# A change to a kernel

A Trainium2 kernel in raw Bass. Each change is traced through the code before it is run; then its result is given, and at the end why.

## The inputs

The reference program's inputs, by name, type and shape:

~~~text
x: float32 [4, 512, 512]
itok_BxS_13_99985: int32 [4, 512]
ctx_2048: float32 [4, 512, 512]
mask_Bx1xS2_ff0: float32 [4, 1, 512]
L0_attn_Wl: float32 [512, 640]
L0_attn_bl: float32 [640]
L0_attn_Wr: float32 [512, 640]
L0_attn_br: float32 [640]
L0_attn_conv_w: float32 [4, 1, 640]
L0_attn_conv_b: float32 [640]
L0_attn_Wa: float32 [640, 640]
L0_attn_ba: float32 [640]
L0_attn_Wi: float32 [640, 640]
L0_attn_bi: float32 [640]
L0_attn_lam: float32 [640]
L0_attn_Wo: float32 [640, 512]
L0_attn_bo: float32 [512]
L0_ffn_router_w: float32 [64, 512]
L0_ffn_router_bias: float32 [64]
L0_ffn_gate_w: float32 [64, 128, 512]
L0_ffn_up_w: float32 [64, 128, 512]
L0_ffn_down_w: float32 [64, 512, 128]
L0_ffn_sh_gate_w: float32 [2, 512, 512]
L0_ffn_sh_up_w: float32 [2, 512, 512]
L0_ffn_sh_down_w: float32 [2, 512, 512]
L1_attn_Wq: float32 [512, 512]
L1_attn_Wk: float32 [512, 512]
L1_attn_Wv: float32 [512, 512]
L1_attn_Wo: float32 [512, 512]
L1_ffn_ln1_w: float32 [512]
L1_ffn_ln2_w: float32 [512]
L1_ffn_kv_d_w: float32 [512, 128]
L1_ffn_q_d_w: float32 [512, 128]
L1_ffn_k_u_w: float32 [128, 256]
L1_ffn_v_u_w: float32 [128, 512]
L1_ffn_q_u_w: float32 [128, 256]
L1_ffn_rope_k_w: float32 [512, 256]
L1_ffn_rope_q_w: float32 [128, 256]
L1_ffn_o_w: float32 [512, 512]
L1_ffn_sh_gate: float32 [512, 256]
L1_ffn_sh_up: float32 [512, 256]
L1_ffn_sh_down: float32 [256, 512]
L1_ffn_r_gate: float32 [7, 512, 256]
L1_ffn_r_up: float32 [7, 512, 256]
L1_ffn_r_down: float32 [7, 256, 512]
L1_ffn_router_w: float32 [512, 7]
L1_ffn_router_b: float32 [7]
~~~

## The kernel

This version passes the check below. Parts that the changes do not touch are left out, as marked.

~~~python
from contextlib import ExitStack, contextmanager
import numpy as np
import concourse.bass as bass
from concourse import mybir
P = 128
B, S, D = 4, 512, 512
TOKENS = B * S
TILES = TOKENS // P
KD = D // P
HID = 640
KH = HID // P
EPS = 1e-5
# ... lines 13 to 20 left out
class Steps:
    def __init__(self, engine, semaphore):
        self.engine, self.semaphore, self.n = engine, semaphore, 0
# ... lines 24 to 27 left out
    def restart(self):
        self.engine.sem_clear(self.semaphore)
        self.n = 0
# ... lines 31 to 45 left out
def rglru_layer(nc, d, x1):
    with stage_of(nc) as ctx:
        def sb(name, shape, dt=F32):
            return ctx.enter_context(nc.sbuf_tensor("A_" + name, shape, dt))
        def sem(name):
            return stage_semaphore(nc, ctx, "A_" + name)
# ... lines 52 to 111 left out
        def _(act):
# ... lines 113 to 124 left out
            def one_pass(b, more):
                for m in range(KH):
                    act.wait_ge(tile_done, b * N + (L + m + 1))
                    if m == 0:
                        act.wait_ge(z_ready, b * KH)
                    nc.scalar.activation(left[:, m, :], ps[:, (L + m) % 8, :], ACT.Gelu_apprx_tanh,
                                         bias=col(vec, "bl", m)).then_inc(act_took, 1)
                for m in range(KH):
                    act.wait_ge(tile_done, b * N + (A_ + m + 1))
                    nc.scalar.activation(a[:, m, :], ps[:, (A_ + m) % 8, :], ACT.Sigmoid,
                                         bias=col(vec, "ba", m)).then_inc(act_took, 1)
                for m in range(KH):
                    act.wait_ge(act_took, b * (3 * KH) + (KH + m + 1))
                    nc.scalar.activation(a[:, m, :], a[:, m, :], ACT.Tanh, scale=rate[:, m:m + 1]).then_inc(a_ready, 1)
                for m in range(KH):
                    act.wait_ge(tile_done, b * N + (I_ + m + 1))
                    nc.scalar.activation(gate_i[:, m, :], ps[:, (I_ + m) % 8, :], ACT.Tanh, scale=0.5,
                                         bias=half_b[:, m:m + 1]).then_inc(act_took, 1)
                for m in range(KH):
                    act.wait_ge(var_ready, b * KH + (m + 1))
                    nc.scalar.activation(beta[:, m, :], beta[:, m, :], ACT.Sqrt).then_inc(beta_ready, 1)
                if more:
                    right(b + 1)
            right(0)
            with act.Fori(0, B - 1) as b:
                one_pass(b, True)
            one_pass(B - 1, False)
        @block.tensor
        def _(pe):
# ... lines 154 to 167 left out
            def one_pass(b, more):
                for m in range(KH):
                    if m + 1 < KH:
                        pe.wait_ge(r_ready, b * KH + (m + 2))
                    else:
                        pe.wait_ge(dve_took, b * 4)
                    product(L + m, wl, m, xT, KD)
                pe.wait_ge(conv_done, b * KH + KH)
                for m in range(KH):
                    if A_ + m >= 8:
                        pe.wait_ge(act_took, b * (3 * KH) + (A_ + m - 8 + 1))
                    product(A_ + m, wa, m, u, KH)
                for m in range(KH):
                    pe.wait_ge(act_took, b * (3 * KH) + (I_ + m - 8 + 1))
                    product(I_ + m, wi, m, u, KH)
                if more:
                    right(b + 1)
                for t in range(4):
                    pe.wait_ge(act_took, b * (3 * KH) + min(O_ + t - 8 + 1, 3 * KH))
                    if t == 3 and more:
                        pe.wait_ge(r_ready, b * KH + (KH + 1))
                    for k in range(KH):
                        if t == 0:
                            pe.wait_ge(z_ready, b * KH + (k + 1))
                        last = nc.tensor.matmul(ps[:, (O_ + t) % 8, :], h[:, k, t * P:(t + 1) * P], wo[:, k, :],
                                                start=(k == 0), stop=(k == KH - 1))
                    last.then_inc(tile_done, 1)
# ... lines 195 to 197 left out
            with pe.Fori(0, B - 1) as b:
                one_pass(b, True)
            one_pass(B - 1, False)
        @block.vector
        def _(dve):
# ... lines 203 to 221 left out
            steps.restart()
# ... lines 223 to 234 left out
            def one_pass(b, more):
                for m in range(KH):
                    dve.wait_ge(a_ready, b * KH + (m + 1))
                    steps.after(nc.vector.tensor_scalar(beta[:, m, :], a[:, m, :], 1.0, None, ALU.add))
                    steps.after(nc.vector.reciprocal(h[:, m, :], beta[:, m, :]))
                    steps.after(nc.vector.tensor_tensor(beta[:, m, :], a[:, m, :], h[:, m, :], ALU.mult))
                    steps.after(nc.vector.tensor_scalar(a[:, m, :], h[:, m, :], 2.0, 1.0, ALU.mult, ALU.subtract))
                    steps.after(nc.vector.tensor_tensor(beta[:, m, :], beta[:, m, :], h[:, m, :], ALU.mult))
                    nc.vector.tensor_scalar(beta[:, m, :], beta[:, m, :], 0.25e-12, None,
                                            ALU.max).then_inc(var_ready, 1)
                for m in range(KH):
                    dve.wait_ge(act_took, b * (3 * KH) + (2 * KH + m + 1))
                    steps.after(nc.vector.scalar_tensor_tensor(out=gate_i[:, m, :], in0=gate_i[:, m, :], scalar=1.0,
                                                               in1=u[:, m, :], op0=ALU.add, op1=ALU.mult))
                    dve.wait_ge(beta_ready, b * KH + (m + 1))
                    steps.after(nc.vector.tensor_tensor(gate_i[:, m, :], gate_i[:, m, :], beta[:, m, :], ALU.mult))
                    steps.after(nc.vector.tensor_tensor_scan(h[:, m, :], a[:, m, :], gate_i[:, m, :], 0.0,
                                                             ALU.mult, ALU.add))
                    nc.vector.tensor_tensor(h[:, m, :], h[:, m, :], left[:, m, :], ALU.mult).then_inc(z_ready, 1)
                if more:
                    convolve(b + 1)
                dve.wait_ge(bias_added, b + 1)
                dve.wait_ge(out_done, b * 16)
                for t in range(4):
                    dve.wait_ge(tile_done, b * N + (OC + t + 1))
                    nc.vector.tensor_tensor(xrow[:, t, :], ps[:, (O_ + t) % 8, :], xrow[:, t, :],
                                            ALU.add).then_inc(dve_took, 1)
                    dve.wait_ge(dve_took, b * 4 + (t + 1))
                    steps.after(nc.vector.bn_stats(stats[:, t, :], xrow[:, t, :]))
                    steps.after(nc.vector.bn_aggr(mv[:, t, :], stats[:, t, :]))
                nc.vector.tensor_scalar(mv[:, :, 1], mv[:, :, 1], EPS, None, ALU.add).then_inc(vars_done, 1)
                dve.wait_ge(rstd_done, b + 1)
                for t in range(4):
                    nc.vector.tensor_scalar(y[:, t, :], xrow[:, t, :], mv[:, t, 0:1], rstd[:, t:t + 1],
                                            ALU.subtract, ALU.mult).then_inc(x1_ready, 1)
                steps.restart()
            convolve(0)
            steps.restart()
            with dve.Fori(0, B - 1) as b:
                one_pass(b, True)
            one_pass(B - 1, False)
# ... lines 276 to 279 left out
def tokenid_expert_layer(nc, d, x1, x2):
    with stage_of(nc) as ctx:
        def sb(name, shape, dt=F32):
            return ctx.enter_context(nc.sbuf_tensor("B_" + name, shape, dt))
        def sem(name):
            return stage_semaphore(nc, ctx, "B_" + name)
        E, T = EXPERTS_B, TILES
        w = sb("w", [P, E, KD, D])
        ident, before, ones = sb("ident", [P, P]), sb("before", [P, P]), sb("ones", [P, P])
# ... lines 289 to 348 left out
        def _(pool):
# ... lines 350 to 379 left out
            def step(i, c, n):
# ... lines 381 to 386 left out
                if c % 2:
                    steps.restart()
            gather(0, 0, 0)
            gather(0, 1, 1)
            steps.restart()
# ... lines 392 to 462 left out
        def _(dve):
# ... lines 464 to 506 left out
            steps.restart()
# ... lines 508 to 534 left out
            def step(i, c, n):
# ... lines 536 to 542 left out
                if c % 2:
                    steps.restart()
# ... lines 545 to 549 left out
def collect(nc, name, slots, shares, choices, acc, slot_rows, out_rows):
    with ExitStack() as ctx:
# ... lines 552 to 574 left out
        def _(pool):
# ... lines 576 to 588 left out
            steps.restart()
            with pool.Fori(0, TILES // AHEAD - 1) as i:
# ... lines 591 to 594 left out
                steps.restart()
# ... lines 596 to 598 left out
        def _(dve):
            steps = Steps(dve, dve_step)
            with dve.Fori(0, TILES // AHEAD) as i:
# ... lines 602 to 628 left out
                steps.restart()
# ... lines 630 to 636 left out
def moe_layer(nc, d, x2, x3):
    with stage_of(nc) as ctx:
        def sb(name, shape, dt=F32):
            return ctx.enter_context(nc.sbuf_tensor("C_" + name, shape, dt))
        def sem(name):
            return stage_semaphore(nc, ctx, "C_" + name)
        def sems(name, n=2):
            return [sem(f"{name}{j}") for j in range(n)]
        ident, before, ones = sb("ident", [P, P]), sb("before", [P, P], BF16), sb("ones", [P, P], BF16)
# ... lines 646 to 665 left out
        with ExitStack() as inner:
# ... lines 667 to 713 left out
            def _(pool):
# ... lines 715 to 720 left out
                steps.restart()
                with pool.Fori(0, PASSES) as i:
# ... lines 723 to 732 left out
                    steps.restart()
# ... lines 734 to 774 left out
            def _(dve):
# ... lines 776 to 780 left out
                steps.restart()
                per_choice = [P, K_C, GROUP, E_C]
                with dve.Fori(0, PASSES) as i:
# ... lines 784 to 834 left out
                    steps.restart()
        with ExitStack() as inner:
# ... lines 837 to 861 left out
            def _(pool):
# ... lines 863 to 870 left out
                steps.restart()
                with pool.Fori(0, PAIRS // 2 - 1) as i:
# ... lines 873 to 875 left out
                    steps.restart()
# ... lines 877 to 992 left out
            def _(dve):
                steps = Steps(dve, dve_step)
                with dve.Fori(0, ROUNDS // SHARED) as g:
# ... lines 996 to 1028 left out
                    steps.restart()
        early.close()
        collect(nc, "C4_", slot_all, weight_all, K_C, acc, slot_rows, x3)
HEADS, DK = 32, 16
GROUPS = 8
Q_RUNS, K_RUNS = ((0, 0, 3), (3, 0, 2), (5, 0, 1)), ((0, 0, 3), (3, 1, 2), (5, 2, 1))
STACK = 6 * DK
def window_attention_layer(nc, d, x3, x4):
    with stage_of(nc) as ctx:
        def sb(name, shape, dt=F32):
            return ctx.enter_context(nc.sbuf_tensor("D_" + name, shape, dt))
        def sem(name):
            return stage_semaphore(nc, ctx, "D_" + name)
# ... lines 1042 to 1050 left out
        q_stack, k_stack = sb("q_stack", [STACK + 3, HEADS, S], BF16), sb("k_stack", [STACK + 3, HEADS, S], BF16)
        v = sb("v", [P, 4, HEADS, DK])
        v_now = [sb(f"v_now{a}", [P, 4, 4, P // 4]) for a in (0, 1)]
        pv = [sb(f"pv{a}", [P, S]) for a in (0, 1)]
        neg_max = sb("neg_max", [P, HEADS, 4])
        m_hi, m_mid, m_lo, m_rest = (sb(n, [P, P], t) for n, t in (("m_hi", BF16), ("m_mid", BF16), ("m_lo", BF16), ("m_rest", F32)))
        probs = [sb(f"probs{a}", [P, 4, 4, 256]) for a in (0, 1)]
        rden = [sb(f"rden{a}", [P, 4, 4]) for a in (0, 1)]
        o = sb("o", [P, 4, D])
        oT = [sb(f"oT{j}", [P, KD, P]) for j in (0, 1)]
        y = sb("y", [P, 4, D])
        stats, mv, rstd, power = sb("stats", [P, 6]), sb("mv", [P, 4, 2]), sb("rstd", [P, 4]), sb("power", [P, 1])
        ps = ctx.enter_context(nc.psum_tensor("D_ps", [P, 8, 512], F32))
        parts_dram = nc.dram_tensor("qk_parts", (2 * KD, 3, P, S), BF16).ap()
        consts_in, w_in, x_in, stored, m_stacked = (sem(n) for n in ("consts_in", "w_in", "x_in", "stored", "m_stacked"))
        y_in, ident_in, wq_in = sem("y_in"), sem("ident_in"), sem("wq_in")
        parted, stacked = [sem(f"parted{j}") for j in (0, 1)], [sem(f"stacked{c}") for c in range(KD)]
        (ready, xT_in_psum, xT_ready, qk_ready, hi_ready, rest_ready, mid_ready, lo_ready, v_in_psum, v_ready,
         scores_ready, max_ready, mT_ready, m_hi_ready, m_rest_ready, m_mid_ready, m_lo_ready) = (sem(n) for n in (
            "ready", "xT_in_psum", "xT_ready", "qk_ready", "hi_ready", "rest_ready", "mid_ready", "lo_ready",
            "v_in_psum", "v_ready", "scores_ready", "max_ready", "mT_ready", "m_hi_ready", "m_rest_ready",
            "m_mid_ready", "m_lo_ready"))
        scoresT_ready, exp_ready, oT_in_psum, oT_ready, out_ready, summed, var_ready, rstd_ready, y_ready = (
            sem(n) for n in ("scoresT_ready", "exp_ready", "oT_in_psum", "oT_ready", "out_ready",
                             "summed", "var_ready", "rstd_ready", "y_ready"))
        v_now_ready, pv_in_psum, pv_ready, pv_turned, o_ready = ([sem(f"{n}{a}") for a in (0, 1)] for n in (
            "v_now_ready", "pv_in_psum", "pv_ready", "pv_turned", "o_ready"))
        dve_step, pool_step = sem("dve_step"), sem("pool_step")
        NEG = 4 * GROUPS
# ... lines 1080 to 1083 left out
        def _(sp):
            sp.dma_start(ident[:], d["ident"]).then_inc(ident_in, 16)
            for w, n, arrived in ((wq, "Wq", wq_in), (wk, "Wk", w_in), (wv, "Wv", w_in), (wo, "Wo", w_in)):
                sp.dma_start(w[:], d["win_" + n].rearrange("(k p) n -> p k n", p=P)).then_inc(arrived, 16)
            sp.dma_start(mask32[:], d["window_mask"]).then_inc(consts_in, 16)
            with sp.Fori(0, B) as b:
                def restack(n):
                    stack, runs = (k_stack, K_RUNS) if n % 2 else (q_stack, Q_RUNS)
# ... lines 1092 to 1104 left out
                sp.dma_start(y[:], x3[bass.ds(b * S, S), :].rearrange("(t p) n -> p t n", p=P)).then_inc(y_in, 16)
                for r, (part, part_ready) in enumerate(((m_hi, m_hi_ready), (m_mid, m_mid_ready), (m_lo, m_lo_ready))):
                    sp.wait_ge(part_ready, b + 1)
                    sp.dma_start(q_stack[STACK + r:STACK + r + 1, :, :].rearrange("o h t -> o (h t)"), part[:]).then_inc(m_stacked, 16)
                sp.wait_ge(y_ready, b * 4 + 4)
                sp.dma_start(x4[bass.ds(b * S, S), :].rearrange("(t p) n -> p t n", p=P), y[:]).then_inc(stored, 16)
            sp.wait_ge(stored, 16 * B)
        @block.gpsimd
        def _(pool):
            pool.dma_start(x[:], x3[0:S, :].rearrange("(t p) n -> p t n", p=P)).then_inc(x_in, 16)
            for a in (0, 1):
                nc.gpsimd.memset(v_now[a][:], 0.0).then_inc(pool_step, 1)
            nc.gpsimd.memset(power[:], -0.5).then_inc(pool_step, 1)
            pool.wait_ge(pool_step, 3)
            for a in (0, 1):
                nc.gpsimd.memset(v_now[a][:, :, :, DK:DK + 1], 1.0)
            def one_pass(b, prefetch):
                if prefetch:
                    pool.wait_ge(xT_in_psum, b * 4 + 4)
                    pool.dma_start(x[:], x3[bass.ds(b * S + S, S), :].rearrange("(t p) n -> p t n", p=P)).then_inc(x_in, 16)
                with pool.Fori(0, HALF) as g:
                    for a in (0, 1):
                        pool.wait_ge(v_ready, b * 4 + 4)
                        pool.wait_ge(pv_in_psum[a], b * HALF + g)
                        nc.gpsimd.tensor_copy(v_now[a][:, :, :, 0:DK],
                                              v[:, :, bass.ds(g * 8 + 4 * a, 4), :]).then_inc(v_now_ready[a], 1)
                for t in range(4):
                    pool.wait_ge(var_ready, b * 4 + (t + 1))
                    nc.gpsimd.tensor_tensor(rstd[:, t:t + 1], mv[:, t, 1:2], power[:], ALU.pow).then_inc(rstd_ready, 1)
            with pool.Fori(0, B - 1) as b:
                one_pass(b, True)
            one_pass(B - 1, False)
# ... lines 1137 to 1183 left out
        def _(pe):
            pe.wait_ge(ident_in, 16)
            with pe.Fori(0, B) as b:
# ... lines 1187 to 1193 left out
                pe.wait_ge(wq_in, 16)
# ... lines 1195 to 1209 left out
                def scores_of_chunk(c):
                    with pe.Fori(0, GC) as g:
                        pe.wait_ge(stacked[c], b * (16 * 6) + 16 * 6)
                        for t in range(4):
                            pe.wait_ge(max_ready, b * NEG + g * 4 + max(c * GC * 4 + t - 1, 0))
                            first = 0 if t else 128
                            for pair in (0, 1):
                                bank = ps[:, 4 + 2 * (t % 2) + pair, :]
                                nc.tensor.matmul(bank.rearrange("p (h q) -> p h q", h=2)[:, :, first:256], ident16[:],
                                                 mask[:, 0, :, first:256], start=True, stop=True)
                                for h in (0, 1):
                                    at, head = h * 256, bass.ds(g * 4 + (c * GC * 4 + 2 * pair + h), 1)
                                    last = nc.tensor.matmul(bank[:, at + first:at + 256], q_stack[0:STACK, head, t * P:(t + 1) * P],
                                                            k_stack[0:STACK, head, (t - 1) * P + first:(t + 1) * P],
                                                            start=False, stop=True, skip_group_check=True)
                            last.then_inc(scores_ready, 1)
                for n in range(6):
                    project(n)
                pe.wait_ge(ready, 1)
                scores_of_chunk(0)
                project(6)
                project(7)
                scores_of_chunk(1)
                pe.wait_ge(rest_ready, b * (2 * KD) + 8)
                values(0)
                scores_of_chunk(2)
                values(1)
                scores_of_chunk(3)
                pe.wait_ge(max_ready, b * NEG + NEG)
                nc.tensor.transpose(ps[:, 4, 0:P], neg_max[:].rearrange("p h t -> p (h t)"), ident[:]).then_inc(mT_ready, 1)
                values(2)
                values(3)
                def scores_for_exp(g, c, kb):
                    pe.wait_ge(exp_ready, b * NEG + g * 8 + max(c * 4 + kb - 1, 0))
                    w = 256 if kb < 3 else 128
                    for pair in (0, 1):
# ... lines 1246 to 1248 left out
                        for h in (0, 1):
                            at, head = h * 256, bass.ds(g * 8 + (4 * c + 2 * pair + h), 1)
                            last = nc.tensor.matmul(bank[:, at:at + w], k_stack[:, head, kb * P:(kb + 1) * P],
# ... lines 1252 to 1299 left out
                        last = nc.tensor.transpose(ps[:, 6 + t % 2, k * P:(k + 1) * P], o[:, t, k * P:(k + 1) * P], ident[:])
                    last.then_inc(oT_in_psum, 1)
                turn(0)
                for t in range(4):
                    if t < 3:
                        turn(t + 1)
                    pe.wait_ge(oT_ready, b * 4 + (t + 1))
                    for k in range(KD):
                        last = nc.tensor.matmul(ps[:, t, :], oT[t % 2][:, k, :], wo[:, k, :],
                                                start=(k == 0), stop=(k == KD - 1))
                    last.then_inc(out_ready, 1)
        @block.vector
        def _(dve):
            steps = Steps(dve, dve_step)
            nc.vector.memset(k_stack[STACK:STACK + 3, :, :], 1.0)
            dve.wait_ge(ident_in, 16)
            dve.wait_ge(consts_in, 16)
            nc.vector.tensor_copy(ident16[:], ident[:])
            nc.vector.tensor_copy(mask[:].rearrange("p a h q -> p (a h q)"),
                                  mask32[:].rearrange("p a h q -> p (a h q)")).then_inc(ready, 1)
            with dve.Fori(0, B) as b:
                def split(n):
                    dve.wait_ge(hi_ready, b * (2 * KD) + (n + 1))
                    nc.vector.tensor_tensor(rest[n % 2][:], ps[:, n % 4, :], hi[n % 2][:], ALU.subtract).then_inc(rest_ready, 1)
                    dve.wait_ge(mid_ready, b * (2 * KD) + (n + 1))
                    nc.vector.tensor_tensor(lo[n % 2][:], rest[n % 2][:], mid[n % 2][:], ALU.subtract).then_inc(lo_ready, 1)
                def maxima_of_chunk(c):
                    with dve.Fori(0, GC) as g:
                        for t in range(4):
# ... lines 1329 to 1346 left out
                with dve.Fori(0, HALF) as g:
# ... lines 1348 to 1357 left out
                    steps.restart()
                dve.wait_ge(y_in, b * 16 + 16)
# ... lines 1360 to 1378 left out
                steps.restart()
FP8_MAX = 448.0
ROUND = 1.5 * 2.0 ** 20
def fp8_layer(nc, d, x4, x5):
    with stage_of(nc) as ctx:
        def sb(name, shape, dt=F32):
            return ctx.enter_context(nc.sbuf_tensor("E_" + name, shape, dt))
        def sem(name):
            return stage_semaphore(nc, ctx, "E_" + name)
# ... lines 1388 to 1399 left out
        turned = ctx.enter_context(nc.psum_tensor("E_turned", [P, 4, 2 * 512], BF16))
        ps = ctx.enter_context(nc.psum_tensor("E_ps", [P, 4, 512], F32))
        ident_in, mask_in, stored = (sem(n) for n in ("ident_in", "mask_in", "stored"))
# ... lines 1403 to 1413 left out
        def _(sp):
# ... lines 1415 to 1417 left out
            sp.dma_start(ident[:], d["ident"]).then_inc(ident_in, 16)
# ... lines 1419 to 1476 left out
        def _(dve):
# ... lines 1478 to 1487 left out
            dve.wait_ge(ident_in, 16)
# ... lines 1489 to 1504 left out
            steps.restart()
            with dve.Fori(0, B) as b:
# ... lines 1507 to 1512 left out
                steps.restart()
            with dve.Fori(0, B // 2) as i:
# ... lines 1515 to 1534 left out
                steps.restart()
NH, HD, RD, LAT = 16, 32, 16, 128
# ... lines 1537 to 1539 left out
LSTACK = 3 * HD
# ... lines 1541 to 1545 left out
def latent_attention(nc, d, x5, h_rows):
    with stage_of(nc) as ctx:
        def sb(name, shape, dt=F32):
            return ctx.enter_context(nc.sbuf_tensor("F_" + name, shape, dt))
        def sem(name):
            return stage_semaphore(nc, ctx, "F_" + name)
# ... lines 1552 to 1565 left out
        q_stack = [sb(f"q_stack{z}", [LSTACK + 3 * (z == 0), NH, S], BF16) for z in (0, 1)]
        k_stack = [sb(f"k_stack{z}", [LSTACK + 3 * (z == 0), NH, S], BF16) for z in (0, 1)]
        v, h = sb("v", [P, 4, NH, HD]), sb("h", [P, 4, D])
        v_now = [sb(f"v_now{a}", [P, 4, 2, P // 2]) for a in (0, 1)]
        pv = [sb(f"pv{a}", [P, S]) for a in (0, 1)]
        neg_max = sb("neg_max", [P, 2 * NH, 4])
        m_hi, m_mid, m_lo, m_rest = (sb(n, [4 * NH, P], t) for n, t in (("m_hi", BF16), ("m_mid", BF16), ("m_lo", BF16), ("m_rest", F32)))
        probs = [sb(f"probs{a}", [P, 2, KEY_AT[4]]) for a in (0, 1)]
        rden = [sb(f"rden{a}", [P, 4, 2]) for a in (0, 1)]
        o, oT = sb("o", [P, 4, D]), [sb(f"oT{j}", [P, KD, P]) for j in (0, 1)]
        mean_sq, rms, power = sb("mean_sq", [P, 4]), sb("rms", [P, 4]), sb("power", [P, 4])
        ps = ctx.enter_context(nc.psum_tensor("F_ps", [P, 8, 512], F32))
        parts_dram = nc.dram_tensor("latent_parts", (2 * KD, 3, P, S), BF16).ap()
        consts_in, x_in, stored, m_stacked = (sem(n) for n in ("consts_in", "x_in", "stored", "m_stacked"))
        h_in, first_in = sem("h_in"), sem("first_in")
        parted, stacked = [sem(f"parted{j}") for j in (0, 1)], [sem(f"stacked{c}") for c in range(KD)]
        (ready, mean_ready, rms_ready, xn_ready, xT_in_psum, xT_ready, low_in_psum, low_ready, raw_in_psum, raw_ready,
         plain_ready, turned_ready, full_ready, hi_ready, rest_ready, mid_ready, lo_ready, v_in_psum, v_ready,
         scores_ready, max_ready, mT_ready, m_hi_ready, m_rest_ready, m_mid_ready, m_lo_ready) = (sem(n) for n in (
            "ready", "mean_ready", "rms_ready", "xn_ready", "xT_in_psum", "xT_ready", "low_in_psum", "low_ready",
            "raw_in_psum", "raw_ready", "plain_ready", "turned_ready", "full_ready", "hi_ready", "rest_ready",
            "mid_ready", "lo_ready", "v_in_psum", "v_ready", "scores_ready", "max_ready", "mT_ready", "m_hi_ready",
            "m_rest_ready", "m_mid_ready", "m_lo_ready"))
        scoresT_ready, exp_ready, oT_in_psum, oT_ready, out_ready, summed = (
            sem(n) for n in ("scoresT_ready", "exp_ready", "oT_in_psum", "oT_ready", "out_ready",
                             "summed"))
        v_now_ready, pv_in_psum, pv_ready, pv_turned, o_ready = ([sem(f"{n}{a}") for a in (0, 1)] for n in (
            "v_now_ready", "pv_in_psum", "pv_ready", "pv_turned", "o_ready"))
# ... lines 1594 to 1601 left out
        def _(sp):
            for t, n in ((ident, "ident"), (ln1, "lat_ln1")):
                sp.dma_start(t[:], d[n]).then_inc(first_in, 16)
            for t, n in ((w_kvd, "lat_kvd"), (w_qd, "lat_qd")):
                sp.dma_start(t[:], d[n].rearrange("(k p) n -> p k n", p=P)).then_inc(first_in, 16)
# ... lines 1607 to 1611 left out
            with sp.Fori(0, B) as b:
                def restack(n):
                    stack, runs = (k_stack, K_RUNS) if n % 2 else (q_stack, Q_RUNS)
# ... lines 1615 to 1628 left out
                sp.dma_start(h[:], x5[bass.ds(b * S, S), :].rearrange("(t p) n -> p t n", p=P)).then_inc(h_in, 16)
                for r, (part, part_ready) in enumerate(((m_hi, m_hi_ready), (m_mid, m_mid_ready), (m_lo, m_lo_ready))):
                    sp.wait_ge(part_ready, b + 1)
                    sp.dma_start(q_stack[0][LSTACK + r:LSTACK + r + 1, :, :].rearrange("o h t -> o (h t)"), part[:]).then_inc(m_stacked, 16)
                sp.wait_ge(summed, b * 4 + 4)
                sp.dma_start(h_rows[bass.ds(b * S, S), :].rearrange("(t p) n -> p t n", p=P), h[:]).then_inc(stored, 16)
            sp.wait_ge(stored, 16 * B)
        @block.gpsimd
        def _(pool):
            pool.dma_start(x[:], x5[0:S, :].rearrange("(t p) n -> p t n", p=P)).then_inc(x_in, 16)
            for a in (0, 1):
                nc.gpsimd.memset(v_now[a][:], 0.0).then_inc(pool_step, 1)
            pool.wait_ge(pool_step, 2)
            for a in (0, 1):
                nc.gpsimd.memset(v_now[a][:, :, :, HD:HD + 1], 1.0)
            nc.gpsimd.memset(power[:], -0.5).then_inc(pool_step, 1)
            pool.wait_ge(pool_step, 3)
            def inverse_root(row):
                pool.wait_ge(mean_ready, row + 1)
                nc.gpsimd.tensor_tensor(rms[:], mean_sq[:], power[:], ALU.pow).then_inc(rms_ready, 1)
            def one_pass(b, more):
                if more:
                    pool.wait_ge(xn_ready, b * 4 + 4)
                    pool.dma_start(x[:], x5[bass.ds(b * S + S, S), :].rearrange("(t p) n -> p t n", p=P)).then_inc(x_in, 16)
                for n in range(C):
                    pool.wait_ge(raw_ready, b * C + (n + 1))
                    nc.gpsimd.tensor_tensor(plain[n % 2][:], raw[n % 2][:], rope[:, 0, :], ALU.mult).then_inc(plain_ready, 1)
                if more:
                    inverse_root(b + 1)
                with pool.Fori(0, HALF) as g:
                    for a in (0, 1):
                        pool.wait_ge(v_ready, b * 4 + 4)
                        pool.wait_ge(pv_in_psum[a], b * HALF + g)
                        nc.gpsimd.tensor_copy(v_now[a][:, :, :, 0:HD],
                                              v[:, :, bass.ds(g * 4 + 2 * a, 2), :]).then_inc(v_now_ready[a], 1)
            inverse_root(0)
            pool.wait_ge(consts_in, 16 * 8)
            with pool.Fori(0, B - 1) as b:
                one_pass(b, True)
            one_pass(B - 1, False)
        @block.scalar
        def _(act):
            act.wait_ge(first_in, 16 * 4)
# ... lines 1672 to 1678 left out
            def one_pass(b, more):
# ... lines 1680 to 1705 left out
                if more:
# ... lines 1707 to 1722 left out
            with act.Fori(0, B - 1) as b:
                one_pass(b, True)
            one_pass(B - 1, False)
        @block.tensor
        def _(pe):
            pe.wait_ge(first_in, 16 * 4)
# ... lines 1729 to 1739 left out
            def one_pass(b, more):
# ... lines 1741 to 1757 left out
                def scores_of_chunk(c):
                    with pe.Fori(0, PC) as g:
                        pe.wait_ge(v_ready, b * 4 + 4)
                        pe.wait_ge(stacked[c], b * (16 * 6) + 16 * 6)
                        for t in range(4):
                            pe.wait_ge(max_ready, b * NS + g * 4 + max(c * PC * 4 + t - 1, 0))
                            w = (t + 1) * P
                            for h in (0, 1):
                                bank = ps[:, 4 + 2 * (t % 2) + h, :]
                                head = bass.ds(g * 2 + (c * PC * 2 + h), 1)
                                for z in (0, 1):
                                    nc.tensor.matmul(bank[:, 0:w], q_stack[z][0:LSTACK, head, t * P:(t + 1) * P],
                                                     k_stack[z][0:LSTACK, head, 0:w], start=(z == 0), stop=True,
# ... lines 1771 to 1790 left out
                if more:
                    latents(b + 1)
                def scores_for_exp(g, c, kb):
                    pe.wait_ge(exp_ready, b * NS + g * 8 + max(c * 4 + kb - 1, 0))
                    w = S - kb * P
                    for h in (0, 1):
                        bank, head = ps[:, 2 * (kb % 2) + h, :], bass.ds(g * 4 + (2 * c + h), 1)
                        for z in (0, 1):
                            nc.tensor.matmul(bank[:, 0:w], k_stack[z][:, head, kb * P:(kb + 1) * P],
# ... lines 1800 to 1828 left out
                if more:
# ... lines 1830 to 1849 left out
                    last.then_inc(oT_in_psum, 1)
                turn(0)
                for t in range(4):
                    if t < 3:
                        turn(t + 1)
                    pe.wait_ge(oT_ready, b * 4 + (t + 1))
                    for k in range(KD):
                        last = nc.tensor.matmul(ps[:, t, :], oT[t % 2][:, k, :], wo[:, k, :],
                                                start=(k == 0), stop=(k == KD - 1))
                    last.then_inc(out_ready, 1)
            latents(0)
            pe.wait_ge(consts_in, 16 * 8)
            pe.wait_ge(ready, 2)
            with pe.Fori(0, B - 1) as b:
                one_pass(b, True)
            one_pass(B - 1, False)
# ... lines 1866 to 1872 stand in the diff
                dve.wait_ge(xT_in_psum, row * KD)
                for t in range(4):
                    steps.after(nc.vector.scalar_tensor_tensor(out=xn[:, t, :], in0=x[:, t, :], scalar=1.0 / D, in1=x[:, t, :],
                                                               op0=ALU.mult, op1=ALU.mult, accum_out=mean_sq[:, t:t + 1]))
                nc.vector.tensor_scalar(mean_sq[:], mean_sq[:], EPS, None, ALU.add).then_inc(mean_ready, 1)
                dve.wait_ge(rms_ready, row + 1)
                for t in range(4):
                    nc.vector.tensor_scalar(xn[:, t, :], x[:, t, :], rms[:, t:t + 1], None, ALU.mult).then_inc(xn_ready, 1)
                steps.restart()
            def one_pass(b, more):
# ... lines 1883 to 1900 left out
                for n in range(C):
                    split(n)
                    if n == 5:
                        steps.restart()
                        maxima_of_chunk(0)
                steps.restart()
                for c in range(1, KD):
                    if c == KD - 1 and more:
                        norm(b + 1)
# ... lines 1910 to 1914 left out
                steps.restart()
                with dve.Fori(0, HALF) as g:
# ... lines 1917 to 1919 left out
                        dve.wait_ge(pv_turned[a], b * HALF + g + 1)
                        turned = ps[:, 6 + a, :].rearrange("p (t h e) -> p t h e", t=4, h=2)
                        steps.after(nc.vector.reciprocal(rden[a][:], turned[:, :, :, HD]))
                        nc.vector.tensor_tensor(
                            o[:, :, bass.ds(g * (4 * HD) + a * (2 * HD), 2 * HD)].rearrange("p t (h e) -> p t h e", h=2),
                            turned[:, :, :, 0:HD], rden[a][:].unsqueeze(3).to_broadcast([P, 4, 2, HD]), ALU.mult
                        ).then_inc(o_ready[a], 1)
                    steps.restart()
                dve.wait_ge(h_in, b * 16 + 16)
                for t in range(4):
# ... lines 1930 to 1935 stand in the diff
            nc.vector.tensor_copy(mask[:].rearrange("p a q -> p (a q)"),
                                  mask32[:].rearrange("p a q -> p (a q)")).then_inc(ready, 1)
            with dve.Fori(0, B - 1) as b:
                one_pass(b, True)
            one_pass(B - 1, False)
def latent_experts(nc, d, h_rows, x5, out):
    with stage_of(nc) as ctx:
        def sb(name, shape, dt=F32):
            return ctx.enter_context(nc.sbuf_tensor("G_" + name, shape, dt))
        def sem(name):
            return stage_semaphore(nc, ctx, "G_" + name)
# ... lines 1947 to 1957 left out
        normed = nc.dram_tensor("normed", (TOKENS, D), F32).ap()
# ... lines 1959 to 1966 left out
        with ExitStack() as inner:
            ctx = inner
            router, bias = sb("router", [P, KD, R]), sb("bias", [P, 4, R])
            hn, h_now, x_res = sb("hn", [P, 4, D]), sb("h_now", [P, KD, S]), sb("x_res", [P, 4, D])
# ... lines 1971 to 1974 left out
            consts_in, x_in, x_added, h_stored = (sem(n) for n in ("consts_in", "x_in", "x_added", "h_stored"))
            acc_in = [sem(f"acc_in{g}") for g in range(4)]
            mean_ready, rms_ready, hn_ready, turned, h_ready, kept, logits_ready, z_ready, exp_ready = (
                sem(n) for n in ("mean_ready", "rms_ready", "hn_ready", "turned", "h_ready", "kept", "logits_ready",
# ... lines 1979 to 1982 left out
            def _(sp):
                for g in range(4):
                    if g == 1:
                        for t, n in ((ident, "ident"), (router, "lat_router"), (ln2, "lat_ln2"), (bias, "lat_bias")):
                            sp.dma_start(t[:], d[n]).then_inc(consts_in, 16)
                    sp.dma_start(acc[:, g * 4:(g + 1) * 4, :], h_rows[g * S:(g + 1) * S, :].rearrange("(t p) n -> p t n", p=P)
                                 ).then_inc(acc_in[g], 16)
                for t, n in ((shared_gate, "gate"), (shared_up, "up"), (shared_down, "down")):
                    sp.dma_start(t[:], d["lat_" + n][R].rearrange("(k p) f -> p k f", p=P)).then_inc(w_in, 16)
                for e in range(R):
                    sp.dma_start(gate_up[:, e, :, 0:F_LAT], d["lat_gate"][e].rearrange("(k p) f -> p k f", p=P)).then_inc(w_in, 16)
                    sp.dma_start(gate_up[:, e, :, F_LAT:2 * F_LAT],
# ... lines 1995 to 2018 stand in the diff
                with act.Fori(0, B) as b:
                    for k in range(KD):
                        act.wait_ge(turned, b * KD + (k + 1))
                        act.wait_ge(kept, b)
                        act.wait_ge(logits_ready, b)
                        nc.scalar.activation(h_now[:, k, :], ps[:, k, :], ACT.Copy, scale=ln2[:, k:k + 1]).then_inc(h_ready, 1)
                    act.wait_ge(z_ready, b + 1)
                    nc.scalar.activation(z[:], z[:], ACT.Exp, scale=-1.0).then_inc(exp_ready, 1)
            @block.tensor
            def _(pe):
                pe.wait_ge(consts_in, 16 * 4)
                with pe.Fori(0, B) as b:
                    pe.wait_ge(hn_ready, b * 4 + 4)
                    pe.wait_ge(h_ready, b * KD)
                    for k in range(KD):
                        for t in range(4):
                            last = nc.tensor.transpose(ps[:, k, t * P:(t + 1) * P], hn[:, t, k * P:(k + 1) * P], ident[:])
                        last.then_inc(turned, 1)
                    pe.wait_ge(h_ready, b * KD + KD)
                    pe.wait_ge(z_ready, b)
                    for t in range(4):
                        for k in range(KD):
                            last = nc.tensor.matmul(ps[:, 4, t * (E - 1):(t + 1) * (E - 1)], h_now[:, k, t * P:(t + 1) * P],
                                                    router[:, k, :], start=(k == 0), stop=(k == KD - 1))
                    last.then_inc(logits_ready, 1)
            @block.vector
            def _(dve):
# ... lines 2046 to 2052 stand in the diff
                        row = acc[:, bass.ds(b * 4 + t, 1), :].rearrange("p o n -> p (o n)")
                        steps.after(nc.vector.scalar_tensor_tensor(out=hn[:, t, :], in0=row, scalar=1.0 / D, in1=row,
                                                                   op0=ALU.mult, op1=ALU.mult, accum_out=mean_sq[:, t:t + 1]))
                    nc.vector.tensor_scalar(mean_sq[:], mean_sq[:], EPS, None, ALU.add).then_inc(mean_ready, 1)
                    dve.wait_ge(rms_ready, b + 1)
# ... lines 2058 to 2063 stand in the diff
                    dve.wait_ge(exp_ready, b + 1)
                    steps.after(nc.vector.tensor_scalar(one[:], z[:], 1.0, None, ALU.add))
                    steps.after(nc.vector.reciprocal(p8[:, :, 0:R], one[:]))
                    for t in range(4):
                        steps.after(nc.vector.max(best[:, t, :], p8[:, t, :]))
                        last = nc.vector.max_index(best_at[:, t, :], best[:, t, :], p8[:, t, :])
                    steps.after(last)
                    nc.vector.tensor_copy(at_all[:, bass.ds(b * 4, 4), :], best_at[:, :, 0:TOP_K])
                    steps.after(nc.vector.tensor_reduce(total[:], best[:, :, 0:TOP_K], AX_X, ALU.add))
                    steps.after(nc.vector.reciprocal(total[:], total[:]))
                    steps.after(nc.vector.tensor_scalar(total[:], total[:], 1.0 / 16, None, ALU.mult))
                    steps.after(nc.vector.tensor_tensor(share_all[:, bass.ds(b * 4, 4), :], best[:, :, 0:TOP_K],
# ... lines 2076 to 2086 stand in the diff
            onehot, incl, places = (sb(n, [P, R, T]) for n in ("onehot", "incl", "places"))
            counts, countsi = sb("counts", [P, R]), sb("countsi", [P, R], I32)
            tiles, cumtiles, start = (sb(n, [P, R]) for n in ("tiles", "cumtiles", "start"))
            slotf, quot, address = sb("slotf", [P, T]), sb("quot", [P, T], I32), sb("address", [P, T], I32)
            myself, tilef, fill = sb("myself", [P, TILES], I32), sb("tilef", [P, TILES_G]), sb("fill", [P, TILES_G], I32)
            th, gu = ([sb(f"{n}{m}", [P, S]) for m in (0, 1)] for n in ("th", "gu"))
            hid = [sb(f"hid{j}", [P, MF, S]) for j in (0, 1)]
            places_in, fill_ready, filled, scattered, who_in = (
                sem(n) for n in ("places_in", "fill_ready", "filled", "scattered", "who_in"))
            onehot_ready, counted, address_ready = sem("onehot_ready"), sem("counted"), sem("address_ready")
# ... lines 2097 to 2213 left out
        with ExitStack() as inner:
# ... lines 2215 to 2246 left out
            def _(pool):
                steps = Steps(pool, pool_step)
                with pool.Fori(0, PASSES) as i:
                    for j in (0, 1):
                        pool.wait_ge(x_turned[j], i)
                        steps.after(nc.gpsimd.tensor_copy(row_now[j][:], who[:, bass.ds(i * 2 + j, 1)]))
                        pool.indirect_dma_start(xg[j][:], None, normed,
                                                bass.IndirectOffsetOnAxis(ap=row_now[j][:], axis=0)).then_inc(gathered[j], 16)
                    steps.restart()
# ... lines 2256 to 2328 left out
            def _(dve):
# ... lines 2330 to 2336 left out
                def step(i, c, first, last):
# ... lines 2338 to 2345 left out
                    if first or c == 2:
                        steps.restart()
# ... lines 2348 to 2393 left out
    seen = np.stack([(c >= r) & (c <= r + P), (c >= r) & (c - P <= r)])
# ... lines 2395 to 2443 left out
~~~

## The check

Each version is built for the chip and then run in the instruction-level simulator with its race detector on. The run must end, and the outputs must be finite and agree with the reference within bounds. A version can fail by a data race, a semaphore race, a deadlock, NaN or inf, wrong values, a read of memory that it has not written, or a refusal by the build. The simulator fills memory that was never written with NaN and refuses most reads of bytes that still belong to an earlier tile.

## Change 1, to the kernel above

~~~diff
--- before.py
+++ after.py
@@ -1866,7 +1866,6 @@
         @block.vector
         def _(dve):
             steps = Steps(dve, dve_step)
-            nc.vector.memset(k_stack[0][LSTACK:LSTACK + 3, :, :], 1.0)
             nc.vector.memset(neg_max[:], 0.0)
             def norm(row):
                 dve.wait_ge(x_in, row * 16 + 16)
@@ -1930,6 +1929,7 @@
                     dve.wait_ge(out_ready, b * 4 + (t + 1))
                     nc.vector.tensor_tensor(h[:, t, :], ps[:, t, :], h[:, t, :], ALU.add).then_inc(summed, 1)
             norm(0)
+            nc.vector.memset(k_stack[0][LSTACK:LSTACK + 3, :, :], 1.0)
             dve.wait_ge(first_in, 16 * 4)
             dve.wait_ge(consts_in, 16 * 8)
             nc.vector.tensor_copy(ident16[:], ident[:]).then_inc(ready, 1)
@@ -1995,24 +1995,31 @@
                                  d["lat_up"][e].rearrange("(k p) f -> p k f", p=P)).then_inc(w_in, 16)
                     sp.dma_start(w_down[:, e, :, :], d["lat_down"][e].rearrange("(k p) f -> p k f", p=P)).then_inc(w_in, 16)
                 with sp.Fori(0, B) as b:
+                    sp.wait_ge(hn_ready, b * 4 + 4)
+                    sp.dma_start(normed[bass.ds(b * S, S), :].rearrange("(t p) n -> p t n", p=P), hn[:]).then_inc(h_stored, 16)
                     sp.wait_ge(x_added, b)
                     sp.dma_start(x_res[:], x5[bass.ds(b * S, S), :].rearrange("(t p) n -> p t n", p=P)).then_inc(x_in, 16)
-                    sp.wait_ge(hn_ready, b * 4 + 4)
-                    sp.dma_start(normed[bass.ds(b * S, S), :].rearrange("(t p) n -> p t n", p=P), hn[:]).then_inc(h_stored, 16)
                 sp.wait_ge(h_stored, 16 * B)
                 sp.wait_ge(w_in, 16 * (3 + 3 * R))
             @block.gpsimd
             def _(pool):
                 nc.gpsimd.memset(power[:], -0.5).then_inc(pool_step, 1)
                 pool.wait_ge(pool_step, 1)
-                with pool.Fori(0, B) as b:
+                def inverse_root(b):
                     pool.wait_ge(mean_ready, b + 1)
                     nc.gpsimd.tensor_tensor(rms[:], mean_sq[:], power[:], ALU.pow).then_inc(rms_ready, 1)
+                def one_pass(b, more):
                     pool.wait_ge(h_ready, b * KD + KD)
                     nc.gpsimd.tensor_copy(hT[:, :, bass.ds(b * S, S)], h_now[:]).then_inc(kept, 1)
+                    if more:
+                        inverse_root(b + 1)
                     pool.wait_ge(x_in, b * 16 + 16)
                     nc.gpsimd.tensor_tensor(acc[:, bass.ds(b * 4, 4), :], acc[:, bass.ds(b * 4, 4), :], x_res[:],
                                             ALU.add).then_inc(x_added, 1)
+                inverse_root(0)
+                with pool.Fori(0, B - 1) as b:
+                    one_pass(b, True)
+                one_pass(B - 1, False)
             @block.scalar
             def _(act):
                 act.wait_ge(consts_in, 16 * 4)
@@ -2046,7 +2053,7 @@
                 steps = Steps(dve, dve_step)
                 dve.wait_ge(consts_in, 16 * 4)
                 nc.vector.memset(p8[:], -1.0)
-                def one_pass(b):
+                def norm(b):
                     dve.wait_ge(turned, b * KD)
                     dve.wait_ge(h_stored, b * 16)
                     for t in range(4):
@@ -2058,6 +2065,8 @@
                     for t in range(4):
                         row = acc[:, bass.ds(b * 4 + t, 1), :].rearrange("p o n -> p (o n)")
                         nc.vector.tensor_scalar(hn[:, t, :], row, rms[:, t:t + 1], None, ALU.mult).then_inc(hn_ready, 1)
+                    steps.restart()
+                def choose(b):
                     dve.wait_ge(logits_ready, b + 1)
                     nc.vector.tensor_tensor(z[:].rearrange("p t e -> p (t e)"), ps[:, 4, 0:4 * (E - 1)],
                                             bias[:].rearrange("p t e -> p (t e)"), ALU.add).then_inc(z_ready, 1)
@@ -2076,11 +2085,13 @@
                                                         total[:].to_broadcast([P, 4, TOP_K]), ALU.mult))
                     steps.restart()
                 dve.wait_ge(acc_in[0], 16)
-                one_pass(0)
+                norm(0)
                 for g in range(1, 4):
                     dve.wait_ge(acc_in[g], 16)
-                with dve.Fori(1, B) as b:
-                    one_pass(b)
+                with dve.Fori(0, B - 1) as b:
+                    norm(b + 1)
+                    choose(b)
+                choose(B - 1)
         with ExitStack() as inner:
             ctx = inner
             before, ones, count_up = sb("before", [P, P]), sb("ones", [P, P]), sb("count_up", [P, TILES_G])
~~~

### Trace

1. Hunks in order.
 - F stage, `_(dve)`: `memset(k_stack[0][LSTACK:LSTACK + 3, :, :], 1.0)` (partitions 96 to 98) moves from the head of the queue to after `norm(0)`.
 - G `_(sp)` loop: the `hn_ready` wait and the `normed` store now precede the `x_added` wait and the `x_res` load.
 - G `_(pool)`: the loop splits into `inverse_root` (`mean_ready`, `rms`, `rms_ready`) and `one_pass` (`hT`, `kept`, `acc`, `x_res`, `x_added`). `inverse_root(b + 1)` comes between `kept` and the `x_in` wait, and the last trip is peeled.
 - G `_(dve)`: `one_pass` splits into `norm` (with its own `steps.restart()`) and `choose`. The order becomes norm(0); {norm(b+1), choose(b)} for b = 0 to 2; choose(3).

2. F memset: who reads rows 96 to 98 first? `scores_for_exp` reads `k_stack[z][:, head, ...]`, all 99 partitions for z=0. `scores_of_chunk` reads only `0:LSTACK`. PE does `pe.wait_ge(ready, 2)` before its loop, and the two `ready` increments sit on VectorE copies behind the memset.

3. The memset carries no increment, so does `ready` cover its bytes? The Trainium skill says VectorE's queue is strict FIFO, but warns that its drain alone does not make a directly following read safe, and that one intervening operation or a semaphore does. Two VectorE copies lie between the memset and `ready` = 2. Moreover the exp scores come after the maxima, which VectorE computes later in the same queue: `m_hi`, `m_mid` and `m_lo` derive from `neg_max` after `max_ready`. This read is far behind the write. Nothing in `norm(0)` touches `k_stack`; it uses `x`, `xn`, `mean_sq`, `rms`. `neg_max` keeps its early memset. The start partition 96 is unchanged and legal.

4. G, first trip, possible cycle. DVE norm(0): `turned`>=0, `h_stored`>=0, then `mean_ready`=1. Pool `inverse_root(0)` gives `rms_ready`=1. DVE writes `hn`, `hn_ready`=4. SP b=0 stores, `h_stored`=16; `x_added`>=0 passes and `x_res` loads, `x_in`=16. PE b=0 transposes, `turned`=4; ACT copies, `h_ready`=4; PE has `z_ready`>=0 and gives `logits_ready`=1.
 Pool one_pass(0): `h_ready`>=4, `kept`=1, then waits `mean_ready`>=2. DVE norm(1) needs `turned`>=4 and `h_stored`>=16, both met without Pool, so it supplies 2. Pool gives `rms_ready`=2, DVE reaches `hn_ready`=8. Pool adds x, `x_added`=1. choose(0) has `logits_ready`=1, gives `z_ready`=1; ACT, waiting there, gives `exp_ready`=1.

5. Middle trip, b=1. norm(2) needs `turned`>=8: PE b=1 transposes need `hn_ready`>=8 and `h_ready`>=4, both had. It needs `h_stored`>=32: SP b=1 store follows `hn_ready`>=8, and SP b=0's `x_res` load asked only `x_added`>=0. Pool one_pass(1) needs `h_ready`>=8: ACT b=1 comes after Exp of b=0, with `kept`>=1 and `logits_ready`>=1. Then `inverse_root(2)` meets `mean_ready`=3. SP's `x_added`>=1 comes from one_pass(0), whose `x_in`>=16 was already issued. No circle forms here.
 Would the old SP order have been a problem? It would have held the store behind `x_added`; the new order puts the store first, so VectorE's wait on `h_stored` never depends on the same trip's `x_res`.

6. Last trips. Loop b=2: norm(3) needs `turned`>=12 (PE b=2 needs `hn_ready`>=12 from norm(2), and PE's b=1 matmuls need `z_ready`>=1), `h_stored`>=48, and `rms_ready`>=4. The last comes from `inverse_root(3)` in one_pass(2), behind `h_ready`>=12. ACT b=2 needs its b=1 Exp (`z_ready`>=2, choose(1), earlier on VectorE). Satisfied. choose(2) needs `logits_ready`>=3: PE b=2 waits `z_ready`>=2, met. choose(3) needs `logits_ready`>=4: `h_ready`>=16 after ACT's b=2 Exp, and `z_ready`>=3 from choose(2). Pool one_pass(3, False) waits `x_in`>=64; SP's fourth load waits `x_added`>=3, from one_pass(2). Every count is reached.

7. `hn` reuse: norm(b+1) overwrites `hn` early. Its readers are PE (closed by `turned`>=(b+1)*4) and the store (closed by `h_stored`>=(b+1)*16, the full count for one DMA in flight). Both waits moved with the code.

8. `rms` and `mean_sq`: Pool writes `rms` for b+1 after `mean_ready`>=b+2 and after `h_ready`>=b*4+4. The latter descends from `turned` and hence all four `hn_ready`, so the tensor_scalar reads of the old `rms` are complete. VectorE rewrites `mean_sq` only after `rms_ready`>=b+1, so Pool's read is over. No overlap.

9. `acc`: Pool adds rows b*4 to b*4+3 while VectorE may read rows (b+1)*4 onward in norm(b+1): disjoint. Are norm(b)'s own reads over? Pool's `h_ready`>=b*4+4 implies `hn_ready` for b. The initial loads are covered by `acc_in[0]` and the `acc_in[1..3]` waits, placed before norm(1). `x_res` is refilled after `x_added`>=b; the add follows its `x_in`.

10. PSUM: choose(b) reads bank 4 while PE may transpose b+1 into banks 0 to 3. PE's next bank 4 write waits `z_ready`>=b+1, incremented by that very read. PE's transposes wait `h_ready`>=b*4, so ACT's reads of banks 0 to 3 are over. Each pair is ordered.

11. `steps`: `norm` ends with a restart. The helper's body is left out; as used, each `after` pairs an increment with a VectorE wait. In `norm` the sums are stepped before the `mean_sq` update, so nothing to `dve_step` remains outstanding at the clear. The count is 0 at loop entry, after norm, and after choose, so the unrolled count agrees with each trip.

12. choose(2) and choose(3) are now neighbours, unlike before. `one`'s read of `z`, the `max_index` group (`steps.after(last)`), `total` and `share_all` are stepped. The unstepped `at_all` copy reads `best_at`, followed by four stepped operations and then choose(3)'s waits on `logits_ready` and `exp_ready` before `max_index` writes `best_at` again. No early overwrite is left.

13. Operands: `b + 1` as an argument appears in `norm(b + 1)` of F; here it also reaches `bass.ds((b+1)*4 + t, 1)`, an ordinary affine offset reaching row 15 of 16. Peeled calls use plain ints. No new buffer or operand type appears.

14. Weighing: no cycle, no unordered pair and no changed arithmetic was found. found none open; the riskiest new access is norm(b+1) writing `hn` ahead of choose(b); it is closed by `dve.wait_ge(turned, b * KD)` and `dve.wait_ge(h_stored, b * 16)`. The version is forecast to pass.

Verdict before the run: it passes the check (chance of passing: 91 in 100).

### Result

The version passed the check.

## Why change 1 passed

A near version failed with a data race:

~~~text
RaceCondition: Serialization hazard (Pool instruction with Q7 core 6 writing SBUF partitions 96-111 then Pool instruction with Q7 core 0 writing SBUF partitions 96-111): the earlier instruction is Pool instruction #382 and engine Pool is only synchronized with Pool instructions through #378 when the current instruction issues; two Q7 cores both reading, or both writing, the same 16 SBUF partitions at the same time can corrupt data and hang the Pool engine (seen on trn2 hardware). Make the Pool engine wait for the earlier instruction's completion before it issues the current one.
Earlier instruction:
[cut]
~~~

From that version to this one (the hunks that bear on the fault; 4 others are left out):

~~~diff
--- before.py
+++ after.py
@@ -1116,5 +1116,4 @@
                 nc.gpsimd.memset(v_now[a][:], 0.0).then_inc(pool_step, 1)
             nc.gpsimd.memset(power[:], -0.5).then_inc(pool_step, 1)
-            nc.gpsimd.memset(k_stack[STACK:STACK + 3, :, :], 1.0).then_inc(ones_ready, 1)
             pool.wait_ge(pool_step, 3)
             for a in (0, 1):
@@ -1314,4 +1312,5 @@
         def _(dve):
             steps = Steps(dve, dve_step)
+            nc.vector.memset(k_stack[STACK:STACK + 3, :, :], 1.0)
             dve.wait_ge(ident_in, 16)
             dve.wait_ge(consts_in, 16)
@@ -1644,5 +1643,4 @@
                 nc.gpsimd.memset(v_now[a][:, :, :, HD:HD + 1], 1.0)
             nc.gpsimd.memset(power[:], -0.5).then_inc(pool_step, 1)
-            nc.gpsimd.memset(k_stack[0][LSTACK:LSTACK + 3, :, :], 1.0).then_inc(ones_ready, 1)
             pool.wait_ge(pool_step, 3)
             def inverse_root(row):
@@ -1933,4 +1930,5 @@
                     nc.vector.tensor_tensor(h[:, t, :], ps[:, t, :], h[:, t, :], ALU.add).then_inc(summed, 1)
             norm(0)
+            nc.vector.memset(k_stack[0][LSTACK:LSTACK + 3, :, :], 1.0)
             dve.wait_ge(first_in, 16 * 4)
             dve.wait_ge(consts_in, 16 * 8)
~~~

The change holds on two points.

In the G stage the easiest break was a wait circle, because `norm(b + 1)` now runs before `choose(b)`. Pool calls `inverse_root(b + 1)` after `kept` but ahead of the `x_in` wait. `norm(b + 1)` needs `turned` and `h_stored` only for trip b, and the store now precedes the `x_added` wait. `hn` is kept by `dve.wait_ge(turned, b * KD)` and `dve.wait_ge(h_stored, b * 16)`.

In the F stage the `k_stack[0][LSTACK:LSTACK + 3, :, :]` memset moves but stays on VectorE, ahead of the copies that raise `ready` to 2, for which PE waits.

The near version put that memset, and its D twin, on Pool right after the `power` memset, with no wait between. LSTACK is 3*32 = 96 and STACK 6*16 = 96. `power` starts at partition 0, so core 6 writes 96-111; the `k_stack` memset starts at 96, so core 0 writes there. The message states that rule and asks for a completion wait. It names no statement: likely `power` then `k_stack`, D's pair first, though F has the same pattern. With both memsets on VectorE, the printed compute instructions of these two Pool queues all start at partition 0.

The trace in hindsight. The forecast was right. Steps 4 to 6 decided it, running the G waits through all four trips; steps 7 to 10 close the buffers. 

Step 2 placed the memset in the VectorE queue, but the trace never asked which Q7 core would write partition 96, the point the near version's message turns on. Step 3 rested partly on left-out lines for how `m_hi`, `m_mid` and `m_lo` are formed, and step 11 on the unprinted `after` method of `Steps`. The simulator run settles both for this version; a run on a chip is not run.

To carry over. When a small memset at a non-zero start partition is placed on Pool, check for a completion wait after earlier Pool instructions writing the same 16 partitions from another start; when a loop is rotated, walk its waits through the first, middle and peeled trips.
